# A change to a kernel

A Trainium2 kernel in Tile for eight cores. Each change is traced through the code before it is run; then its result is given, and at the end why.

## The inputs

From the reference program:

~~~python
kernel_name = 'mk_vit_tower_postln_d1_tok_img768_r4_ba472e'
~~~

The reference program's inputs, by name, type and shape, before any split over the cores:

~~~text
x: bfloat16 [16, 3, 112, 112]
L0_tok_W: bfloat16 [192, 768]
L0_tok_b: bfloat16 [192]
L0_attn_Wq: bfloat16 [192, 192]
L0_attn_Wk: bfloat16 [192, 192]
L0_attn_Wv: bfloat16 [192, 192]
L0_attn_Wu: bfloat16 [192, 192]
L0_attn_Wg: bfloat16 [36, 192]
L0_attn_Wo: bfloat16 [192, 192]
L0_attn_prior_mu: bfloat16 [1, 1, 12, 16]
L0_attn_prior_log_tau: bfloat16 [1, 1, 12, 1]
L0_ffn_gate_weight: bfloat16 [16, 192]
L0_ffn_Wg: bfloat16 [16, 768, 192]
L0_ffn_Wu: bfloat16 [16, 768, 192]
L0_ffn_Wd: bfloat16 [16, 192, 768]
L0_ffn_Ws_g: bfloat16 [384, 192]
L0_ffn_Ws_u: bfloat16 [384, 192]
L0_ffn_Ws_d: bfloat16 [192, 384]
~~~

## The kernel

This version passes the check below.

~~~python
import ml_dtypes
import numpy as np
import concourse.bass as bass
from concourse import mybir
from concourse.mybir import AluOpType as A, ActivationFunctionType as F, AxisListType as AX
M8 = ("core_a", "core_b", "hbm")
NT = 98
MT = 113
H = 12
D = 192
TP = 112
NC = 7
NA = NC * TP
NB = 112
ACT_CH = ((0, 2, 4, 6), (0, 2, 4))
def input_shard_spec():
    return {
        "x": (M8, None, None, None),
        "L0_ffn_gate_weight": (M8, None),
        "L0_ffn_Wg": (M8, None, None),
        "L0_ffn_Wu": (M8, None, None),
        "L0_ffn_Wd": (M8, None, None),
    }
def _tables():
    L, dh = 49, 16
    row = np.arange(MT)
    img = (row >= 64).astype(int)
    t = row - 64 * img
    valid = t < L
    t = np.where(valid, t, 0)
    same = (img[:, None] == img[None, :]) & valid[:, None] & valid[None, :]
    causal = (same & (t[:, None] <= t[None, :])).astype(np.float64)
    causal[~valid, ~valid] = 1.0
    block = same.astype(np.float64) / L
    n = np.where(valid, t + 1, 1).astype(np.float64)
    dmat = block - np.where(same, causal, 0.0) / n[None, :]
    cen = np.where(same, np.eye(MT), 0.0) - block
    inv = 1.0 / 10000.0 ** (np.arange(0, dh, 2, dtype=np.float32) / np.float32(dh))
    ang = np.arange(L, dtype=np.float32)[:, None] * inv[None, :].astype(np.float32)
    cos = np.repeat(np.cos(ang), 2, axis=-1)[t]
    sin = np.repeat(np.sin(ang), 2, axis=-1)[t]
    sgn = np.concatenate([-np.ones(8), np.ones(8)])
    sin = sin * sgn[None, :]
    cols, parts = {}, []
    off = 0
    def add(name, a):
        nonlocal off
        a = np.asarray(a, dtype=np.float32)
        full = np.zeros((MT, a.shape[1]), np.float32)
        full[: a.shape[0]] = a
        cols[name] = (off, off + a.shape[1])
        off += a.shape[1]
        parts.append(full)
    add("ident", np.eye(MT))
    add("causal", causal)
    add("dmat", dmat)
    add("cen", cen)
    add("n", n[:, None])
    add("rn", (1.0 / n)[:, None])
    add("nepsrn", (-1e-12 / n)[:, None])
    w = TP * (NC - np.arange(NC))
    for e in range(2):
        kap = np.array([0.5 if q in ACT_CH[e] else 1.0 for q in range(NC)])
        cr = np.zeros((MT, 8))
        cr[0, :NC] = kap * (w - 1) + 0.5 * TP * np.array([sum(1 for r in ACT_CH[e] if r < q) for q in range(NC)])
        add(f"nkap{e}", np.tile(-kap, (MT, 1)))
        add(f"cst{e}", cr)
    tab = np.concatenate(parts, axis=1)
    bt = np.zeros((128, MT + 2 * D + 96 + 32), np.float32)
    bt[:MT, 0:MT] = causal
    for c in range(2):
        bt[:96, MT + c * D + c * 96:MT + c * D + c * 96 + 96] = np.eye(96)
    hb = np.arange(96) // 16
    bt[:96, MT + 2 * D:MT + 2 * D + 96] = np.eye(96) - (hb[:, None] == hb[None, :]) / 16.0
    bt[:MT, MT + 2 * D + 96:MT + 2 * D + 112] = cos
    bt[:MT, MT + 2 * D + 112:] = sin
    b16 = ml_dtypes.bfloat16
    return np.ascontiguousarray(tab), cols, bt.astype(b16), np.eye(128, dtype=np.float32).astype(b16)
def kernel(tc, ins, outs):
    nc = tc.nc
    bf, f32, i32 = mybir.dt.bfloat16, mybir.dt.float32, mybir.dt.int32
    V, S, P, T, Y = nc.vector, nc.scalar, nc.gpsimd, nc.tensor, nc.sync
    tab_np, cols, bt_np, id_np = _tables()
    tab_d = nc.inline_tensor(tab_np, name="tab")
    bt_d = nc.inline_tensor(bt_np, name="bt")
    id_d = nc.inline_tensor(id_np, name="idn")
    groups = [list(range(8))]
    ET = mybir.EngineType
    with tc.sbuf_pool(name="sb", bufs=1) as sb, tc.sbuf_pool(name="rot", bufs=2) as rot, \
            tc.psum_pool(name="pw", bufs=1) as pw, tc.psum_pool(name="fl", bufs=1) as fl, tc.psum_pool(name="pm", bufs=2) as pm, \
            tc.psum_pool(name="pb", bufs=4) as pb, tc.manual_schedule(engines={ET.PE, ET.Activation, ET.DVE}):
        xs = sb.tile([42, 1792], bf, name="xs")
        Y.dma_start(out=xs[:], in_=ins["x"].rearrange("n c (i pi) w -> (n c i) (pi w)", pi=16))
        wt_in = sb.tile([96, 2, 2, 384], bf, name="wt_in")
        wtv = ins["L0_tok_W"].rearrange("(a p) (g k) -> g p a k", p=96, g=2)
        idt = sb.tile([128, 128], bf, name="idt")
        S.dma_start(out=wt_in[:, 0], in_=wtv[0])
        Y.dma_start(out=idt[:], in_=id_d[:])
        S.dma_start(out=wt_in[:, 1], in_=wtv[1])
        S.preload_act_table_set("natural_log_exp_and_others")
        bcol = sb.tile([96, 2], bf, name="bcol")
        P.dma_start(out=bcol[:], in_=ins["L0_tok_b"].rearrange("(a p) -> p a", p=96))
        wq_in = sb.tile([96, 4, 2, D], bf, name="wq_in")
        def wload(i, nm):
            Y.dma_start(out=wq_in[:, i], in_=ins["L0_attn_" + nm].rearrange("(a p) d -> p a d", p=96))
        wload(0, "Wu")
        wload(1, "Wq")
        bt = sb.tile([128, bt_np.shape[1]], bf, name="bt")
        Y.dma_start(out=bt[:], in_=bt_d[:])
        wload(2, "Wk")
        tab = sb.tile([MT, tab_np.shape[1]], f32, name="tab")
        Y.dma_start(out=tab[:], in_=tab_d[:])
        wload(3, "Wv")
        def tb(name, p=MT):
            a, b = cols[name]
            return tab[0:p, a:b]
        identf = tb("ident")
        identb = idt[:]
        causb = bt[0:MT, 0:MT]
        idp = bt[0:96, MT:MT + 2 * D].rearrange("p (c d) -> p c d", c=2)
        cenw = bt[0:96, MT + 2 * D:MT + 2 * D + 96]
        cosb = bt[0:MT, MT + 2 * D + 96:MT + 2 * D + 112]
        sinb = bt[0:MT, MT + 2 * D + 112:MT + 2 * D + 128]
        wz = sb.tile([128, 512], bf, name="wz")
        V.memset(wz[:], 0.0)
        xr = sb.tile([42, 7, 256], bf, name="xr")
        xrv = xr[:].rearrange("p j (pi pj) -> p j pi pj", pi=16)
        xsv = xs[:].rearrange("p (pi j pj) -> p j pi pj", pi=16, j=7)
        V.tensor_copy(xrv[:, 0:5], xsv[:, 0:5])
        S.copy(xrv[:, 5:7], xsv[:, 5:7])
        bcf = sb.tile([96, 2], f32, name="bcf")
        hT = sb.tile([96, 2, 128], bf, name="hT")
        P.memset(hT[:].rearrange("p a (n t) -> p (a n) t", n=2)[:, :, 49:64], 0.0)
        lt = sb.tile([MT, H], bf, name="lt")
        P.dma_start(out=lt[:], in_=ins["L0_attn_prior_log_tau"].rearrange("a b h d -> (a b) (h d)").to_broadcast([MT, H]))
        mu = sb.tile([MT, D], bf, name="mu")
        P.dma_start(out=mu[:], in_=ins["L0_attn_prior_mu"].rearrange("a b h d -> (a b) (h d)").to_broadcast([MT, D]))
        wg_in = sb.tile([36, D], bf, name="wg_in")
        P.dma_start(out=wg_in[:], in_=ins["L0_attn_Wg"][:, :])
        gw_in = sb.tile([2, D], bf, name="gw_in")
        P.dma_start(out=gw_in[:], in_=ins["L0_ffn_gate_weight"][:, :])
        eg_in = sb.tile([128, 2, 6, D], bf, name="eg_in")
        eu_in = sb.tile([128, 2, 6, D], bf, name="eu_in")
        ed_in = sb.tile([96, 2, 2, 768], bf, name="ed_in")
        sg_in = sb.tile([128, 3, D], bf, name="sg_in")
        su_in = sb.tile([128, 3, D], bf, name="su_in")
        sd_in = sb.tile([96, 2, 384], bf, name="sd_in")
        wo_in = sb.tile([96, 2, D], bf, name="wo_in")
        def eload(e):
            Y.dma_start(out=eg_in[:, e], in_=ins["L0_ffn_Wg"][e].rearrange("(f p) d -> p f d", p=128))
            Y.dma_start(out=eu_in[:, e], in_=ins["L0_ffn_Wu"][e].rearrange("(f p) d -> p f d", p=128))
            Y.dma_start(out=ed_in[:, e], in_=ins["L0_ffn_Wd"][e].rearrange("(a p) f -> p a f", p=96))
        Y.dma_start(out=wo_in[:], in_=ins["L0_attn_Wo"].rearrange("(a p) d -> p a d", p=96))
        eload(0)
        eload(1)
        Y.dma_start(out=sg_in[:], in_=ins["L0_ffn_Ws_g"].rearrange("(f p) d -> p f d", p=128))
        Y.dma_start(out=su_in[:], in_=ins["L0_ffn_Ws_u"].rearrange("(f p) d -> p f d", p=128))
        Y.dma_start(out=sd_in[:], in_=ins["L0_ffn_Ws_d"].rearrange("(a p) f -> p a f", p=96))
        mxb = sb.tile([H, 2, 64], f32, name="mxb")
        P.memset(mxb[:], 0.0)
        cf0 = sb.tile([MT, 2, H, 3], f32, name="cf0")
        P.memset(cf0[:, 1, :, 2], 1.0)
        epst = sb.tile([128, 1], f32, name="epst")
        P.memset(epst[:], 1e-5)
        lnb = sb.tile([MT, 1], f32, name="lnb")
        P.memset(lnb[:], float(10.0 * np.log(2.0)))
        P.tensor_copy(bcf[:], bcol[:])
        qkp = sb.tile([MT, 24, 32], bf, name="qkp")
        P.memset(qkp[:, :, 16:32], 0.0)
        cfp = sb.tile([MT, 2, H, 32], bf, name="cfp")
        P.memset(cfp[:], 0.0)
        am = sb.tile([MT, 4, 3, 64], bf, name="am")
        P.memset(am[0:64, :, :, 49:64], 0.0)
        cau = sb.tile([MT, 49], bf, name="cau")
        P.tensor_copy(cau[0:64], causb[0:64, 0:49])
        P.tensor_copy(cau[64:MT], causb[64:MT, 64:MT])
        oneh = sb.tile([TP, 2, NC, NB], bf, name="oneh")
        P.memset(oneh[:], 0.0)
        for k in range(2):
            for q in range(NC):
                P.memset(oneh[:, k, q, q:q + 1], 1.0 if k == 0 else 0.5)
        cstw = sb.tile([1, 2, NB], f32, name="cstw")
        P.memset(cstw[:], 0.0)
        oner = sb.tile([1, TP], f32, name="oner")
        P.memset(oner[:], 1.0)
        slot_i = sb.tile([TP, NT], i32, name="slot_i")
        P.iota(slot_i[:], pattern=[[1, NT]], base=0, channel_multiplier=0)
        slot = sb.tile([TP, NT], bf, name="slot")
        P.tensor_copy(slot[:], slot_i[:])
        idx = sb.tile([TP, NC, TP], i32, name="idx")
        P.iota(idx[:], pattern=[[-1, NC], [-NC, TP]], base=1023, channel_multiplier=0)
        idxc = sb.tile([TP, NC], i32, name="idxc")
        P.iota(idxc[:], pattern=[[-1, NC]], base=1023, channel_multiplier=-NC)
        hT_all = sb.tile([96, 2, 8, NT], bf, name="hT_all")
        h_all = sb.tile([TP, NC, D], bf, name="h_all")
        STr = [sb.tile([NT, 8, NT], bf, name=f"STr{e}") for e in range(2)]
        oer = [sb.tile([NT, 8, D], bf, name=f"oer{e}") for e in range(2)]
        o_all = sb.tile([112, 7 * D], bf, name="o_all")
        egT = sb.tile([96, 2, 2, 768], bf, name="egT")
        euT = sb.tile([96, 2, 2, 768], bf, name="euT")
        edT = sb.tile([128, 2, 6, D], bf, name="edT")
        sgT = sb.tile([96, 2, 384], bf, name="sgT")
        suT = sb.tile([96, 2, 384], bf, name="suT")
        sdT = sb.tile([128, 3, D], bf, name="sdT")
        def bank(shape, pool):
            return (fl if pool is None else pool).tile(shape, bf, name="pt", tag="fl" if pool is None else "wt" if pool is pw else "big")
        def gu_fill(src, dst, e, a, pool=None):
            pt = bank([96, 768], pool)
            for f in range(6):
                T.transpose(pt[:, f * 128:(f + 1) * 128], src[:, e, f, a * 96:(a + 1) * 96], identb)
            return lambda cp: cp(dst[:, e, a], pt[:])
        def d_tr(src, dst, pool):
            pt = bank([128, 3, D], pool)
            for f in range(3):
                for a in range(2):
                    T.transpose(pt[:, f, a * 96:(a + 1) * 96], src[:, a, f * 128:(f + 1) * 128], identb[0:96, 0:96])
            return lambda cp: cp(dst, pt[:])
        def d_fill(e, q, pool=None):
            return d_tr(ed_in[:, e, :, q * 384:(q + 1) * 384], edT[:, e, q * 3:q * 3 + 3], pool)
        def sd_fill(pool=None):
            return d_tr(sd_in, sdT[:], pool)
        def s_fill(src, dst, pool=None):
            pt = bank([96, 2, 384], pool)
            for a in range(2):
                for f in range(3):
                    T.transpose(pt[:, a, f * 128:(f + 1) * 128], src[:, f, a * 96:(a + 1) * 96], identb)
            return lambda cp: cp(dst[:], pt[:])
        woT = sb.tile([96, 2, D], bf, name="woT")
        def wo_fill():
            pt = bank([96, 2, D], None)
            for a in range(2):
                for b in range(2):
                    T.transpose(pt[:, b, a * 96:(a + 1) * 96], wo_in[:, a, b * 96:(b + 1) * 96], identb[0:96, 0:96])
            return lambda cp: cp(woT[:], pt[:])
        gwb = sb.tile([96, 2, 2, TP], bf, name="gwb")
        gwc = sb.tile([96, 2, 2], bf, name="gwc")
        def gw_fill():
            pg = bank([96, 2, 2], None)
            for a in range(2):
                T.transpose(pg[:, a], gw_in[:, a * 96:(a + 1) * 96], identb[0:2, 0:2])
            def ev(cp):
                cp(gwc[:], pg[:])
                P.tensor_copy(gwb[:], gwc[:].unsqueeze(3).to_broadcast([96, 2, 2, TP]))
            return ev
        VC, SC = V.tensor_copy, S.copy
        def busy(n, cols=512, pool=fl, tag="fl"):
            pt = pool.tile([128, 512], f32, name="pt", tag=tag)
            for _ in range(n):
                T.matmul(pt[:, 0:cols], wz[:, 0:128], wz[:, 0:cols], start=True, stop=True)
        busy(6, 512, pw, "wt")
        wT = sb.tile([128, 6, D], bf, name="wT")
        xT = sb.tile([128, 2, 7, 42], bf, name="xT")
        aT = sb.tile([96, 2, 612], bf, name="aT")
        vT = sb.tile([96, 2, D], bf, name="vT")
        def w_tr(g, cp):
            pt = pb.tile([128, 3, D], bf, name="pt", tag="big")
            for c in range(3):
                for a in range(2):
                    T.transpose(pt[:, c, a * 96:(a + 1) * 96], wt_in[:, g, a][:, c::3], identb[0:96, 0:96])
            cp(wT[:, g * 3:(g + 1) * 3], pt[:])
        def x_tr(g, cp):
            pt = pb.tile([128, 7, 42], bf, name="ptx", tag="big")
            for j in range(7):
                T.transpose(pt[:, j], xr[:, j, g * 128:(g + 1) * 128], identb[0:42, 0:42])
            cp(xT[:, g], pt[:])
        def a_tr(i, pool, tag, cp):
            pt = pool.tile([96, 2, D], bf, name="pt", tag=tag)
            for a in range(2):
                for b in range(2):
                    T.transpose(pt[:, b, a * 96:(a + 1) * 96], wq_in[:, i, a, b * 96:(b + 1) * 96], identb[0:96, 0:96])
            cp(aT[:, :, i * D:(i + 1) * D], pt[:])
        x_tr(0, VC)
        x_tr(1, SC)
        w_tr(0, VC)
        w_tr(1, VC)
        a_tr(0, pw, "wt", SC)
        tau = sb.tile([MT, H], f32, name="tau")
        V.tensor_scalar(tau[:], lt[:], -50.0, 30.0, A.max, A.min)
        S.activation(tau[:], tau[:], F.Exp)
        taumu = sb.tile([MT, D], bf, name="taumu")
        V.tensor_tensor(taumu[:].rearrange("p (h d) -> p h d", h=H), mu[:].rearrange("p (h d) -> p h d", h=H),
                        tau[:].unsqueeze(2).to_broadcast([MT, H, 16]), A.mult)
        xTv = xT[:].rearrange("p g j (n c i) -> p g c n i j", n=2, c=3)
        ph = [pm.tile([96, NT], f32, name=f"ph{a}", tag="sm") for a in range(2)]
        for g in range(2):
            for a in range(2):
                for c in range(3):
                    T.matmul(ph[a][:], wT[:, g * 3 + c, a * 96:(a + 1) * 96], xTv[:, g, c], start=(g == 0 and c == 0), stop=(g == 1 and c == 2))
        for a in range(2):
            V.tensor_tensor(hT[:, a].rearrange("p (n t) -> p n t", n=2)[:, :, 0:49], ph[a][:].rearrange("p (n t) -> p n t", n=2),
                            bcol[:, a:a + 1].unsqueeze(2).to_broadcast([96, 2, 49]), A.add)
        hTf = sb.tile([96, 2, NT], f32, name="hTf")
        hTc = sb.tile([96, 2, NT], bf, name="hTc")
        hTl = sb.tile([96, 2, NT], bf, name="hTl")
        def proj(ps, w, c0, c1):
            for a in range(2):
                T.matmul(ps, hT[:, a, 0:MT], w[:, a, c0:c1], start=(a == 0), stop=(a == 1))
        a_tr(1, fl, "fl", SC)
        pu = pb.tile([MT, D], f32, name="pu", tag="big")
        proj(pu[:], aT, 0, 192)
        u = sb.tile([MT, D], bf, name="u")
        V.tensor_copy(u[:], pu[:])
        for a in range(2):
            S.activation(hTf[:, a], ph[a][:], F.Identity, bias=bcf[:, a:a + 1])
        P.tensor_copy(hTc[:], hTf[:])
        P.tensor_tensor(hTl[:], hTf[:], hTc[:], A.subtract)
        rden = sb.tile([MT, H], f32, name="rden")
        V.tensor_scalar(rden[:], tau[:], tb("n"), -4.0, A.add, A.mult)
        V.reciprocal(rden[:], rden[:])
        pqk = pb.tile([MT, 24, 16], f32, name="pqk", tag="big")
        a_tr(2, pw, "wt", SC)
        proj(pqk[:, 0:12].rearrange("p a b -> p (a b)"), aT, 192, 384)
        pus = pb.tile([MT, D], f32, name="pus", tag="big")
        T.matmul(pus[:], causb, u[:], start=True, stop=False)
        T.matmul(pus[:], identb[0:MT, 0:MT], taumu[:], start=False, stop=True)
        proj(pqk[:, 12:24].rearrange("p a b -> p (a b)"), aT, 384, 576)
        qkb = sb.tile([MT, 24, 16], bf, name="qkb")
        S.copy(qkb[:], pqk[:])
        prod = sb.tile([MT, H, 16], f32, name="prod")
        V.tensor_tensor(prod[:].rearrange("p a b -> p (a b)"), pus[:], u[:], A.mult)
        sraw = sb.tile([MT, H], f32, name="sraw")
        V.tensor_reduce(sraw[:], prod[:], AX.X, A.add)
        ep = sb.tile([MT, 2, H], f32, name="ep")
        V.tensor_tensor(ep[:, 1], sraw[:], rden[:], A.mult)
        pt = pw.tile([96, 2, D], f32, name="ptv", tag="wt")
        for a in range(2):
            for b in range(2):
                T.matmul(pt[:, b, a * 96:(a + 1) * 96], wq_in[:, 3, a, b * 96:(b + 1) * 96], cenw, start=True, stop=True)
        S.copy(vT[:], pt[:])
        pt = fl.tile([96, 2, 36], bf, name="pt", tag="fl")
        for b in range(2):
            T.transpose(pt[:, b], wg_in[:, b * 96:(b + 1) * 96], identb[0:36, 0:36])
        S.copy(aT[:, :, 576:612], pt[:])
        busy(2, 512, pm, "sm")
        psT = pb.tile([H, MT], f32, name="psT", tag="big")
        T.transpose(psT[:], ep[:, 1], identf)
        busy(1, 512, pm, "sm")
        pe = fl.tile([MT, H], f32, name="pe", tag="fl")
        T.matmul(pe[:], identf, ep[:, 1], start=True, stop=False)
        qk = sb.tile([MT, 24, 16], bf, name="qk")
        t2 = sb.tile([MT, 24, 16], bf, name="t2")
        V.tensor_tensor(t2[:, :, 0:8], qkb[:, :, 8:16], sinb[:, 0:8].unsqueeze(1).to_broadcast([MT, 24, 8]), A.mult)
        V.tensor_tensor(t2[:, :, 8:16], qkb[:, :, 0:8], sinb[:, 8:16].unsqueeze(1).to_broadcast([MT, 24, 8]), A.mult)
        P.tensor_tensor(qk[:], qkb[:], cosb.unsqueeze(1).to_broadcast([MT, 24, 16]), A.mult)
        mx = sb.tile([H, 2], f32, name="mx")
        V.tensor_reduce(mx[:, 0:1], psT[:, 0:49], AX.X, A.max, negate=True)
        V.tensor_reduce(mx[:, 1:2], psT[:, 64:113], AX.X, A.max, negate=True)
        V.tensor_copy(mxb[:, :, 0:49], mx[:].unsqueeze(2).to_broadcast([H, 2, 49]))
        pvg = pb.tile([MT, 228], f32, name="pvg", tag="big")
        proj(pvg[:, 0:36], aT, 576, 612)
        busy(1, 512, pm, "sm")
        T.matmul(pe[:], mxb[:].rearrange("h n l -> h (n l)")[:, 0:MT], identf[0:H, 0:H], start=False, stop=True)
        proj(pvg[:, 36:228], vT, 0, 192)
        eg = sb.tile([MT, H, 2], f32, name="eg")
        S.activation(ep[:, 0], pe[:], F.Exp)
        V.tensor_tensor(qkp[:, :, 0:16], qk[:], t2[:], A.add)
        sq = sb.tile([MT, 24, 16], f32, name="sq")
        S.activation(sq[:], qkp[:, :, 0:16], F.Square)
        S.activation(eg[:], pvg[:, 0:36].rearrange("p (h g) -> p h g", g=3)[:, :, 0:2], F.Exp, scale=-1.0)
        pst = pm.tile([MT, 60], f32, name="pst", tag="sm")
        ep2 = ep[:].rearrange("p a h -> p (a h)")
        ptq = pw.tile([128, 6, 128], bf, name="ptq", tag="wt")
        for g in range(6):
            T.transpose(ptq[:, g, 0:MT], qkp[:, g * 4:(g + 1) * 4].rearrange("p a b -> p (a b)"), identb[0:MT, 0:MT])
        T.matmul(pst[:, 0:12], tb("causal"), ep[:, 0], start=True, stop=True)
        T.matmul(pst[:, 12:36], tb("dmat"), ep2, start=True, stop=True)
        T.matmul(pst[:, 36:60], tb("cen"), ep2, start=True, stop=True)
        ss = sb.tile([MT, 24], f32, name="ss")
        ra = sb.tile([MT, H], f32, name="ra")
        nrm = sb.tile([MT, 24], f32, name="nrm")
        sig = sb.tile([MT, H, 2], f32, name="sig")
        bet0 = sb.tile([MT, H], f32, name="bet0")
        qkT = sb.tile([128, 6, MT], bf, name="qkT")
        ev_a = gu_fill(eg_in, egT, 0, 0)
        P.tensor_scalar(eg[:], eg[:], 1.0, None, A.add)
        for e in range(2):
            P.tensor_copy(cstw[:, e, 0:8], tb(f"cst{e}", 1))
        S.copy(qkT[:], ptq[:, :, 0:MT])
        V.tensor_reduce(ss[:], sq[:], AX.X, A.add)
        V.tensor_scalar(ra[:], pst[:, 0:12], 1e-12, None, A.add)
        V.tensor_scalar(ss[:], ss[:], 1e-24, float(2.0 ** 20), A.max, A.mult)
        V.reciprocal(ra[:], ra[:])
        V.reciprocal(sig[:], eg[:])
        V.tensor_copy(cf0[:, 1, :, 0:2], pst[:, 36:60].rearrange("p (a h) -> p h a", a=2))
        V.tensor_tensor(bet0[:], sig[:, :, 0], sig[:, :, 1], A.subtract)
        S.activation(nrm[:], ss[:], F.Ln)
        S.activation(nrm[:], nrm[:], F.Exp, scale=-0.5, bias=lnb[:])
        vc = sb.tile([MT, H, 16], bf, name="vc")
        S.copy(vc[:].rearrange("p h d -> p (h d)"), pvg[:, 36:228])
        def scores(src, b):
            pq = pb.tile([MT, 3, 49], f32, name="pq", tag="big")
            for g in range(3):
                for lo, hi in ((0, 64), (64, MT)):
                    T.matmul(pq[lo:hi, g], src[32 * b:32 * b + 32, 3 + g, lo:hi], src[32 * b:32 * b + 32, g, lo:lo + 49],
                             start=True, stop=True)
            return pq
        qkm = sb.tile([MT, 4, 3, 49], bf, name="qkm")
        pqs = [scores(qkT, b) for b in range(4)]
        busy(3, 512, pm, "sm")
        ev_a(SC)
        ev = wo_fill()
        ev(SC)
        bet = cf0[:, 0, :, 1]
        al = cf0[:, 0, :, 0]
        V.tensor_tensor(al, ra[:], sig[:, :, 1], A.mult)
        V.tensor_scalar(bet, bet0[:], tb("rn"), None, A.mult)
        g2 = sb.tile([MT, H], f32, name="g2")
        g1 = sb.tile([MT, H], f32, name="g1")
        V.scalar_tensor_tensor(g1[:], pst[:, 12:24], tb("nepsrn"), al, A.add, A.mult)
        V.tensor_tensor(g2[:], pst[:, 24:36], bet, A.mult)
        V.tensor_tensor(cf0[:, 0, :, 2], g1[:], g2[:], A.add)
        V.tensor_tensor(cfp[:].rearrange("p c h f -> p (c h) f")[:, :, 0:3], cf0[:].rearrange("p c h f -> p (c h) f"),
                        nrm[:].unsqueeze(2).to_broadcast([MT, 24, 3]), A.mult)
        def mask(b):
            V.tensor_tensor(qkm[:, b], pqs[b][:], cau[:].unsqueeze(1).to_broadcast([MT, 3, 49]), A.mult)
        mask(0)
        mask(1)
        ptc = pw.tile([128, 6, 128], bf, name="ptc", tag="wt")
        for g in (3, 4, 5, 0, 1, 2):
            T.transpose(ptc[:, g, 0:MT], cfp[:, g // 3, (g % 3) * 4:(g % 3) * 4 + 4].rearrange("p a b -> p (a b)"), identb[0:MT, 0:MT])
        cT = sb.tile([128, 6, MT], bf, name="cT")
        V.tensor_copy(cT[:], ptc[:, :, 0:MT])
        mask(2)
        mask(3)
        ev = gu_fill(eg_in, egT, 0, 1)
        ev(SC)
        for b in range(4):
            pq = scores(cT, b)
            V.tensor_tensor(am[:, b, :, 0:49], pq[:], qkm[:, b], A.mult)
        busy(2, 512, pm, "sm")
        po = pm.tile([MT, H, 16], f32, name="po", tag="sm")
        for b in range(4):
            for g in range(3):
                h = g * 4 + b
                T.matmul(po[0:64, h], am[0:49, b, g, 0:64], vc[0:49, h], start=True, stop=True)
                T.matmul(po[64:MT, h], am[64:MT, b, g, 0:49], vc[64:MT, h], start=True, stop=True)
        px = pm.tile([NT, D], f32, name="px", tag="sm")
        for a in range(2):
            T.matmul(px[:], hTc[:, a], idp[:, a], start=(a == 0), stop=False)
            T.matmul(px[:], hTl[:, a], idp[:, a], start=False, stop=False)
        ev = gu_fill(eu_in, euT, 0, 0)
        ev_su = s_fill(su_in, suT, pb)
        busy(2, 512, pb, "big")
        osq = sb.tile([MT, H, 16], f32, name="osq")
        S.activation(osq[:], po[:], F.Square)
        ovar = sb.tile([MT, H], f32, name="ovar")
        V.tensor_reduce(ovar[:], osq[:], AX.X, A.add)
        S.activation(ovar[:], ovar[:], F.Ln, scale=1.0 / 16.0, bias=epst[0:MT])
        S.activation(ovar[:], ovar[:], F.Exp, scale=-0.5)
        on = sb.tile([MT, H, 16], bf, name="on")
        V.tensor_tensor(on[:], po[:], ovar[:].unsqueeze(2).to_broadcast([MT, H, 16]), A.mult)
        ev(SC)
        ev_su(SC)
        pto = pw.tile([96, 2, 128], bf, name="pto", tag="wt")
        onf = on[:].rearrange("p a b -> p (a b)")
        for a in range(2):
            T.transpose(pto[:, a, 0:MT], onf[:, a * 96:(a + 1) * 96], identb[0:MT, 0:MT])
        ev_sd = sd_fill(pb)
        oT = sb.tile([96, 2, NT], bf, name="oT")
        V.tensor_copy(oT[:].rearrange("p a (n t) -> p a n t", n=2), pto[:].rearrange("p a (n t) -> p a n t", n=2)[:, :, :, 0:49])
        ev_sd(VC)
        for a in range(2):
            T.matmul(px[:], oT[:, a], woT[:, a], start=False, stop=(a == 1))
        evs = [gw_fill()]
        evs[0](SC)
        evs = [d_fill(0, 0, pb), gu_fill(eu_in, euT, 0, 1, pb)]
        def layernorm(src, dst, nm):
            st = sb.tile([NT, 6], f32, name="st" + nm)
            V.bn_stats(st[:], src)
            mv = sb.tile([NT, 2], f32, name="mv" + nm)
            V.bn_aggr(mv[:], st[:])
            rs = sb.tile([NT, 1], f32, name="rs" + nm)
            S.activation(rs[:], mv[:, 1:2], F.Ln, bias=epst[0:NT])
            S.activation(rs[:], rs[:], F.Exp, scale=-0.5)
            cx = sb.tile([NT, D], f32, name="cx" + nm)
            V.tensor_scalar(cx[:], src, mv[:, 0:1], None, A.subtract)
            S.activation(dst, cx[:], F.Copy, scale=rs[:])
        h1 = sb.tile([NT, D], bf, name="h1")
        layernorm(px[:], h1[:], "a")
        S.preload_act_table_set("silu_and_others")
        busy(3, 512, pm, "sm")
        pth = pw.tile([96, 2, NT], bf, name="pth", tag="wt")
        for a in range(2):
            T.transpose(pth[:, a], h1[:, a * 96:(a + 1) * 96], identb[0:NT, 0:NT])
        h1T = sb.tile([96, 2, NT], bf, name="h1T")
        V.tensor_copy(h1T[:], pth[:])
        with tc.collective(replica_groups=groups, shared_outs=[hT_all[:], h_all[:]], sems=2) as cc:
            s1, s2 = cc.sems
            cc.remote_dma_broadcast_einops(hT_all[:], h1T[:], remote_sem=s1, repeat="R p c t -> S p c R t")
            cc.remote_dma_broadcast_einops(h_all[:], h1[:], remote_sem=s2, repeat="R (a b) f -> S (R a) b f", sizes={"a": 14, "b": 7})
            cc.wait_inc(s1, 16, acquire=[hT_all[:]])
            cc.wait_inc(s2, 16, acquire=[h_all[:]])
        def ffn_mm(ps, w, x, f0):
            for f in range(3):
                for a in range(2):
                    T.matmul(ps[:, f], w[:, a, (f0 + f) * 128:(f0 + f + 1) * 128], x[:, a], start=(a == 0), stop=(a == 1))
        evs[0](SC)
        evs[1](VC)
        ev = d_fill(0, 1, pb)
        ev(SC)
        ev = gu_fill(eg_in, egT, 1, 0)
        ev(VC)
        ev = gu_fill(eg_in, egT, 1, 1, pb)
        ev(SC)
        ev = gu_fill(eu_in, euT, 1, 0, pb)
        ev(VC)
        Lk = sb.tile([TP, 2, NA], i32, name="Lk")
        Lci = sb.tile([TP, 2, NC], i32, name="Lci")
        Lc = Lci[:].bitcast(f32)
        acc = sb.tile([TP, 2, NC], f32, name="acc")
        rank = sb.tile([TP, 2, NC], f32, name="rank")
        Sm = sb.tile([TP, 2, NC, NT], bf, name="Sm")
        xeT = sb.tile([96, 2, 2, NT], bf, name="xeT")
        hv = [hT_all[:, a].rearrange("p r t -> p (r t)").rearrange("p (r b) -> p b r", b=NC) for a in range(2)]
        halves = ((0, 4), (4, 7))
        idf1 = identf[0:1, 0:1]
        pLc, pc, G, pS = {}, {}, {}, {}
        def key_mm(e, i):
            b0, b1 = halves[i]
            pl = pb.tile([TP, (b1 - b0) * TP], f32, name="pl", tag="big")
            for a in range(2):
                T.matmul(pl[:], gwb[:, a, e], hv[a][:, b0:b1], start=(a == 0), stop=(a == 1))
            return pl
        def key_ev(e, i, pl):
            b0, b1 = halves[i]
            V.scalar_tensor_tensor(Lk[:, e, b0 * TP:b1 * TP], pl[:].bitcast(i32), -1024,
                                   idx[:, b0:b1].rearrange("p b r -> p (b r)"), A.bitwise_and, A.bitwise_or)
        def keys(e, which=(0, 1)):
            for i in which:
                key_ev(e, i, key_mm(e, i))
        def key_cols():
            plc = pm.tile([TP, 2, NC], f32, name="plc", tag="sm")
            for b in range(NC):
                for a in range(2):
                    T.matmul(plc[:, :, b], hv[a][:, b], gwc[:, a], start=(a == 0), stop=(a == 1))
            V.scalar_tensor_tensor(Lci[:], plc[:].bitcast(i32), -1024, idxc[:].unsqueeze(1).to_broadcast([TP, 2, NC]),
                                   A.bitwise_and, A.bitwise_or)
        def compare(e, r):
            Lf = Lk[:, e].bitcast(f32)
            w = NA - r * TP
            g = rot.tile([TP, w], bf, name=f"G{r}")
            if r in ACT_CH[e]:
                S.activation(g[:], Lf[:, NA - w:], F.Sign, scale=-1.0, bias=Lc[:, e, r:r + 1], accum_out=acc[:, e, r:r + 1])
            else:
                V.tensor_scalar(g[:], Lf[:, NA - w:], Lc[:, e, r:r + 1], 0.0, A.is_lt, A.add, accum_out=acc[:, e, r:r + 1])
            G[e, r] = g
        def colstart(e):
            pc[e] = pm.tile([TP, NB], f32, name="pc", tag="sm")
            T.matmul(pc[e][:], oner[:], cstw[:, e], start=True, stop=False)
        def colsum(e, r, stop=False):
            k = 1 if r in ACT_CH[e] else 0
            for q in range(r + 1, NC):
                T.matmul(pc[e][:], G[e, r][:, (q - r) * TP:(q - r + 1) * TP], oneh[:, k, q], start=False, stop=stop and q == NC - 1)
        tmp = [sb.tile([TP, NC], f32, name=f"tmp{e}") for e in range(2)]
        def rows(e):
            V.tensor_tensor(tmp[e][:], acc[:, e], tb(f"nkap{e}", TP), A.mult)
        def ranks(e):
            V.tensor_tensor(rank[:, e], tmp[e][:], pc[e][:, 0:NC], A.add)
        def select(e, r0, r1):
            V.tensor_tensor(Sm[:, e, r0:r1], slot[:].unsqueeze(1).to_broadcast([TP, r1 - r0, NT]),
                            rank[:, e, r0:r1].unsqueeze(2).to_broadcast([TP, r1 - r0, NT]), A.is_equal)
        def gather(e):
            px2 = pm.tile([96, 2, NT], f32, name="px2", tag="sm")
            for a in range(2):
                for r in range(NC):
                    T.matmul(px2[:, a], h_all[:, r, a * 96:(a + 1) * 96], Sm[:, e, r], start=(r == 0), stop=(r == NC - 1))
            return px2
        oe = [sb.tile([NT, D], bf, name=f"oe{e}") for e in range(2)]
        ST = [sb.tile([NT, 8, NT], bf, name=f"ST{e}") for e in range(2)]
        sc = [sb.tile([NT, 1], f32, name=f"sc{e}") for e in range(2)]
        act = [sb.tile([128, 6, NT], bf, name=f"act{e}") for e in range(2)]
        def score(e):
            pls = pm.tile([NT, 1], f32, name="pls", tag="sm")
            for a in range(2):
                T.matmul(pls[:], xeT[:, e, a], gwb[:, a, e, 0:1], start=(a == 0), stop=(a == 1))
            S.activation(sc[e][:], pls[:], F.Tanh, scale=0.5)
            P.tensor_scalar(sc[e][:], sc[e][:], 1.0, 0.5, A.add, A.mult)
        def ffn_up(e, q):
            pgt = pb.tile([128, 3, NT], f32, name="pgt", tag="big")
            put = pb.tile([128, 3, NT], f32, name="put", tag="big")
            ffn_mm(pgt, egT[:, e], xeT[:, e], q * 3)
            ffn_mm(put, euT[:, e], xeT[:, e], q * 3)
            return pgt, put
        def ffn_half(ps, w, e, q):
            ffn_mm(ps, w[:, e], xeT[:, e], q * 3)
        def ffn_act(e, q, pgt, put):
            sgt = rot.tile([128, 3, NT], bf, name="sgt")
            S.activation(sgt[:], pgt[:], F.Silu)
            V.tensor_tensor(act[e][:, q * 3:q * 3 + 3], put[:], sgt[:], A.mult)
        def sel_tr(e):
            pS[e] = (fl if e else pw).tile([NT, NC, TP], bf, name="pS", tag="fl" if e else "wt")
            for r in range(NC):
                T.transpose(pS[e][:, r], Sm[:, e, r], identb[0:TP, 0:TP])
        def sel_copy(e, cp):
            cp(ST[e][:].rearrange("p s t -> p (s t)").rearrange("p (r b) -> p b r", b=NC), pS[e][:])
        def down_mm(e, pd, q):
            for f in range(3 * q, 3 * q + 3):
                T.matmul(pd[:], act[e][:, f], edT[:, e, f], start=(f == 0), stop=(f == 5))
        def ffn_down(e):
            pd = pm.tile([NT, D], f32, name="pd", tag="sm")
            down_mm(e, pd, 0)
            down_mm(e, pd, 1)
            V.tensor_scalar(oe[e][:], pd[:], sc[e][:], None, A.mult)
        def send(sem, dst, src, **kw):
            cc.remote_dma_broadcast_einops(dst[:], src[:], remote_sem=sem, **kw)
            cc.wait_inc(sem, 16, acquire=[dst[:]])
        with tc.collective(replica_groups=groups, shared_outs=[STr[0][:], STr[1][:], oer[0][:], oer[1][:], o_all[:]], sems=5) as cc:
            s_st, s_oe, s_o = cc.sems[0:2], cc.sems[2:4], cc.sems[4]
            keys(0)
            key_cols()
            ev = gu_fill(eu_in, euT, 1, 1)
            ev(SC)
            keys(1)
            ev_a = d_fill(1, 0)
            ev_b = d_fill(1, 1, pb)
            ev_sg = s_fill(sg_in, sgT, pw)
            compare(0, 0)
            compare(0, 1)
            for r in range(2, NC):
                compare(0, r)
            colstart(0)
            for r in (0, 2, 1, 4, 3):
                colsum(0, r)
            colsum(0, 5, True)
            colstart(1)
            compare(1, 5)
            rows(0)
            for r in (6, 0, 2, 4):
                compare(1, r)
            ranks(0)
            select(0, 0, 4)
            select(0, 4, NC)
            compare(1, 1)
            compare(1, 3)
            rows(1)
            colsum(1, 5)
            colsum(1, 0)
            px2 = gather(0)
            S.copy(xeT[:, 0], px2[:])
            ev_sg(SC)
            ev_b(SC)
            colsum(1, 2)
            colsum(1, 4)
            colsum(1, 1)
            p0 = [pb.tile([128, 3, NT], f32, name=n, tag="big") for n in ("pgt", "put")]
            ffn_half(p0[0], egT, 0, 0)
            colsum(1, 3, True)
            ranks(1)
            select(1, 0, 4)
            select(1, 4, NC)
            ffn_half(p0[1], euT, 0, 0)
            ffn_act(0, 0, *p0)
            ev_a(SC)
            sel_tr(0)
            p1 = ffn_up(0, 1)
            ffn_act(0, 1, *p1)
            px2 = gather(1)
            S.copy(xeT[:, 1], px2[:])
            sel_copy(0, SC)
            send(s_st[0], STr[0], ST[0], rearrange="R p S f -> S p R f")
            sel_tr(1)
            sel_copy(1, VC)
            send(s_st[1], STr[1], ST[1], rearrange="R p S f -> S p R f")
            p0 = ffn_up(1, 0)
            ffn_act(1, 0, *p0)
            score(0)
            score(1)
            p1 = ffn_up(1, 1)
            ffn_act(1, 1, *p1)
            ffn_down(0)
            send(s_oe[0], oer[0], oe[0], repeat="R p f -> S p R f")
            ffn_down(1)
            send(s_oe[1], oer[1], oe[1], repeat="R p f -> S p R f")
            hs = sb.tile([128, 3, NT], bf, name="hs")
            pgt = pb.tile([128, 3, NT], f32, name="pgt", tag="big")
            put = pb.tile([128, 3, NT], f32, name="put", tag="big")
            ffn_mm(pgt, sgT, h1T, 0)
            ffn_mm(put, suT, h1T, 0)
            sgt = rot.tile([128, 3, NT], bf, name="sgt")
            S.activation(sgt[:], pgt[:], F.Silu)
            V.tensor_tensor(hs[:], put[:], sgt[:], A.mult)
            S.preload_act_table_set("natural_log_exp_and_others")
            pz = pm.tile([NT, D], f32, name="pz", tag="sm")
            T.matmul(pz[:], identb[0:NT, 0:NT], h1[:], start=True, stop=False)
            for f in range(3):
                T.matmul(pz[:], hs[:, f], sdT[:, f], start=False, stop=False)
            for r in range(8):
                T.matmul(pz[:], STr[0][:, r], oer[0][:, r], start=False, stop=False)
            for r in range(8):
                T.matmul(pz[:], STr[1][:, r], oer[1][:, r], start=False, stop=(r == 7))
            of = sb.tile([NT, D], bf, name="of")
            layernorm(pz[:], of[:], "b")
            cc.remote_dma_broadcast_einops(o_all[:].rearrange("p (b f) -> p b f", b=7), of[:], remote_sem=s_o,
                                           repeat="R (a b) f -> S (R a) b f", sizes={"a": 14, "b": 7})
            cc.wait_inc(s_o, 16, acquire=[o_all[:]])
        Y.dma_start(out=outs[0].rearrange("n l d -> (n l d)").rearrange("(p f) -> p f", p=112), in_=o_all[:])
~~~

## The check

Each version is built for the chip and then run in the instruction-level simulator with its race detector on. The run must end, and the outputs must be finite and agree with the reference within bounds. A version can fail by a data race, a semaphore race, a deadlock, NaN or inf, wrong values, a read of memory that it has not written, or a refusal by the build. The simulator fills memory that was never written with NaN and refuses most reads of bytes that still belong to an earlier tile. Tile gives a tile its slot at its first write; tiles of one tag take their slots in the order in which the code first writes them, while other ready work may be reordered; a deadlock over slots is found when the kernel is built.

## Change 1, to the kernel above

~~~diff
--- before.py
+++ after.py
@@ -11,7 +11,7 @@
 TP = 112
 NC = 7
 NA = NC * TP
-NB = 112
+NB = 96
 ACT_CH = ((0, 2, 4, 6), (0, 2, 4))
 def input_shard_spec():
     return {
@@ -181,7 +181,7 @@
                 P.memset(oneh[:, k, q, q:q + 1], 1.0 if k == 0 else 0.5)
         cstw = sb.tile([1, 2, NB], f32, name="cstw")
         P.memset(cstw[:], 0.0)
-        oner = sb.tile([1, TP], f32, name="oner")
+        oner = sb.tile([1, 128], f32, name="oner")
         P.memset(oner[:], 1.0)
         slot_i = sb.tile([TP, NT], i32, name="slot_i")
         P.iota(slot_i[:], pattern=[[1, NT]], base=0, channel_multiplier=0)
@@ -191,6 +191,10 @@
         P.iota(idx[:], pattern=[[-1, NC], [-NC, TP]], base=1023, channel_multiplier=0)
         idxc = sb.tile([TP, NC], i32, name="idxc")
         P.iota(idxc[:], pattern=[[-1, NC]], base=1023, channel_multiplier=-NC)
+        gt = [[sb.tile([TP, NA - r * TP + 16], bf, name=f"G{e}{r}") for r in range(NC)] for e in range(2)]
+        for e in range(2):
+            for r in range(NC):
+                P.memset(gt[e][r][:, NA - r * TP:], 0.0)
         hT_all = sb.tile([96, 2, 8, NT], bf, name="hT_all")
         h_all = sb.tile([TP, NC, D], bf, name="h_all")
         STr = [sb.tile([NT, 8, NT], bf, name=f"STr{e}") for e in range(2)]
@@ -483,7 +487,7 @@
         for a in range(2):
             T.transpose(pth[:, a], h1[:, a * 96:(a + 1) * 96], identb[0:NT, 0:NT])
         h1T = sb.tile([96, 2, NT], bf, name="h1T")
-        V.tensor_copy(h1T[:], pth[:])
+        V.tensor_copy(h1T[:].rearrange("p c (b a) -> p c b a", b=NC), pth[:].rearrange("p c (a b) -> p c b a", b=NC))
         with tc.collective(replica_groups=groups, shared_outs=[hT_all[:], h_all[:]], sems=2) as cc:
             s1, s2 = cc.sems
             cc.remote_dma_broadcast_einops(hT_all[:], h1T[:], remote_sem=s1, repeat="R p c t -> S p c R t")
@@ -504,6 +508,8 @@
         ev(SC)
         ev = gu_fill(eu_in, euT, 1, 0, pb)
         ev(VC)
+        ev = gu_fill(eu_in, euT, 1, 1)
+        ev(SC)
         Lk = sb.tile([TP, 2, NA], i32, name="Lk")
         Lci = sb.tile([TP, 2, NC], i32, name="Lci")
         Lc = Lci[:].bitcast(f32)
@@ -511,15 +517,15 @@
         rank = sb.tile([TP, 2, NC], f32, name="rank")
         Sm = sb.tile([TP, 2, NC, NT], bf, name="Sm")
         xeT = sb.tile([96, 2, 2, NT], bf, name="xeT")
-        hv = [hT_all[:, a].rearrange("p r t -> p (r t)").rearrange("p (r b) -> p b r", b=NC) for a in range(2)]
+        hv = [hT_all[:, c].rearrange("p r (b a) -> p b r a", b=NC) for c in range(2)]
         halves = ((0, 4), (4, 7))
         idf1 = identf[0:1, 0:1]
-        pLc, pc, G, pS = {}, {}, {}, {}
+        pc, G, pS = {}, {}, {}
         def key_mm(e, i):
             b0, b1 = halves[i]
             pl = pb.tile([TP, (b1 - b0) * TP], f32, name="pl", tag="big")
             for a in range(2):
-                T.matmul(pl[:], gwb[:, a, e], hv[a][:, b0:b1], start=(a == 0), stop=(a == 1))
+                T.matmul(pl[:].rearrange("p (b r a) -> p b r a", b=b1 - b0, r=8), gwb[:, a, e], hv[a][:, b0:b1], start=(a == 0), stop=(a == 1))
             return pl
         def key_ev(e, i, pl):
             b0, b1 = halves[i]
@@ -538,24 +544,23 @@
         def compare(e, r):
             Lf = Lk[:, e].bitcast(f32)
             w = NA - r * TP
-            g = rot.tile([TP, w], bf, name=f"G{r}")
+            g = gt[e][r][:, 0:w]
             if r in ACT_CH[e]:
-                S.activation(g[:], Lf[:, NA - w:], F.Sign, scale=-1.0, bias=Lc[:, e, r:r + 1], accum_out=acc[:, e, r:r + 1])
+                S.activation(g, Lf[:, NA - w:], F.Sign, scale=-1.0, bias=Lc[:, e, r:r + 1], accum_out=acc[:, e, r:r + 1])
             else:
-                V.tensor_scalar(g[:], Lf[:, NA - w:], Lc[:, e, r:r + 1], 0.0, A.is_lt, A.add, accum_out=acc[:, e, r:r + 1])
-            G[e, r] = g
+                V.tensor_scalar(g, Lf[:, NA - w:], Lc[:, e, r:r + 1], 0.0, A.is_lt, A.add, accum_out=acc[:, e, r:r + 1])
         def colstart(e):
-            pc[e] = pm.tile([TP, NB], f32, name="pc", tag="sm")
+            pc[e] = pm.tile([128, NB], f32, name="pc", tag="sm")
             T.matmul(pc[e][:], oner[:], cstw[:, e], start=True, stop=False)
         def colsum(e, r, stop=False):
             k = 1 if r in ACT_CH[e] else 0
             for q in range(r + 1, NC):
-                T.matmul(pc[e][:], G[e, r][:, (q - r) * TP:(q - r + 1) * TP], oneh[:, k, q], start=False, stop=stop and q == NC - 1)
+                T.matmul(pc[e][:], gt[e][r][:, (q - r) * TP:(q - r) * TP + 128], oneh[:, k, q], start=False, stop=stop and q == NC - 1)
         tmp = [sb.tile([TP, NC], f32, name=f"tmp{e}") for e in range(2)]
         def rows(e):
             V.tensor_tensor(tmp[e][:], acc[:, e], tb(f"nkap{e}", TP), A.mult)
         def ranks(e):
-            V.tensor_tensor(rank[:, e], tmp[e][:], pc[e][:, 0:NC], A.add)
+            V.tensor_tensor(rank[:, e], tmp[e][:], pc[e][0:TP, 0:NC], A.add)
         def select(e, r0, r1):
             V.tensor_tensor(Sm[:, e, r0:r1], slot[:].unsqueeze(1).to_broadcast([TP, r1 - r0, NT]),
                             rank[:, e, r0:r1].unsqueeze(2).to_broadcast([TP, r1 - r0, NT]), A.is_equal)
@@ -608,8 +613,6 @@
             s_st, s_oe, s_o = cc.sems[0:2], cc.sems[2:4], cc.sems[4]
             keys(0)
             key_cols()
-            ev = gu_fill(eu_in, euT, 1, 1)
-            ev(SC)
             keys(1)
             ev_a = d_fill(1, 0)
             ev_b = d_fill(1, 1, pb)
@@ -678,7 +681,8 @@
             ffn_mm(put, suT, h1T, 0)
             sgt = rot.tile([128, 3, NT], bf, name="sgt")
             S.activation(sgt[:], pgt[:], F.Silu)
-            V.tensor_tensor(hs[:], put[:], sgt[:], A.mult)
+            V.tensor_tensor(hs[:].rearrange("p f (a b) -> p f b a", b=NC), put[:].rearrange("p f (b a) -> p f b a", b=NC),
+                            sgt[:].rearrange("p f (b a) -> p f b a", b=NC), A.mult)
             S.preload_act_table_set("natural_log_exp_and_others")
             pz = pm.tile([NT, D], f32, name="pz", tag="sm")
             T.matmul(pz[:], identb[0:NT, 0:NT], h1[:], start=True, stop=False)
~~~

### Trace

1. The hunks, in order.
   - `NB` 112 → 96: narrows `oneh` [112,2,7,NB] bf16, `cstw` [1,2,NB] f32 and the `pc` tiles.
   - `oner` goes from [1,112] to [1,128] f32.
   - Fourteen `gt` tiles in `sb`, named `G{e}{r}`, width `NA - r*TP + 16`; GpSimd zeroes the last 16 columns.
   - The `h1T` copy permutes its 98 columns.
   - `gu_fill(eu_in, euT, 1, 1)` and its `ev(SC)` move ahead of the second collective (tag "fl").
   - `hv` becomes a 4-D view; `pLc` is dropped; the `key_mm` output is viewed as (b r a).
   - `compare` writes `gt`; `pc` becomes [128,96] in "sm"; `colsum` reads 128 columns; `ranks` reads rows 0:TP.
   - The `hs` product un-permutes.

2. `NB`. `oneh[:, k, q, q:q + 1]` writes column q ≤ 6, below 96. `cstw[:, e, 0:8]` is inside 96. `ranks` reads `pc[e][0:TP, 0:NC]`, columns 0..6. The memsets of `oneh` and `cstw` cover the whole tiles. `nkap` and `cst` do not depend on `NB`. This closes.

3. `colstart`: lhsT `oner[:]` [1,128], rhs `cstw[:, e]` [1,96], output [128,96] f32 = 384 bytes per partition, inside one 2 KiB bank. `P.memset(oner[:], 1.0)` covers all 128 entries. With start=True it writes all 128 rows × 96 columns, so every later accumulating matmul adds onto written elements. The Trainium skill's PSUM page says a write without `first_mm` accumulates where the bit is set; the first matmul sets it for exactly the columns used afterwards.

4. `colsum` bounds. The slice is `(q - r) * TP:(q - r) * TP + 128`.
   - r=0: q=1 reads 112:240; q=3 reads 336:464; q=6 reads 672:800. The tile width is 784+16=800.
   - r=3: q=6 reads 336:464; the width is 448+16=464.
   - r=5: q=6 reads 112:240; the width is 224+16=240.
   - r=6: no iteration.
   
   The largest end is (6-r)*112+128 = 784-112r+16, the width exactly, so nothing runs out of bounds.

5. Are all those bytes written? `compare` writes `gt[e][r][:, 0:w]`, w = 784-112r, and the memset writes `NA - r * TP:`, which starts at w. The two are disjoint and together cover the tile. In a middle trip (r=0, q=3) columns 448..463 are the next block's comparison values, finite (0/1 or −1/0/1). They become output rows 112..127 of `pc`. Does anything read those rows? `ranks` is the sole reader and takes 0:TP. Rows 0..111 get the same columns as before. Zero padding only reaches rows ≥112 as well, so the sums are unchanged.

6. Order of compares and colsums. For e=0 all seven compares precede the colsums 0,2,1,4,3,5. For e=1: compare 5, 6, 0, 2, 4, 1, 3, and then colsum 5, 0, 2, 4, 1, 3. Each `compare(1, r)` precedes its `colsum(1, r)` in the code. `G[e, r]` no longer exists; is it still read? `colsum` was its reader and now uses `gt`. `pLc` has no remaining use. The GpSimd memsets carry tracked dependencies to PE. GpSimd does not touch PSUM here.

7. Slots and space. The earlier `G{r}` had two rotating slots each: 3136 columns × 2 B × 2 = 12544 B. Now: 800+688+576+464+352+240+128 = 3248 columns × 2 B × 2 = 12992 B, +448. `oneh` loses 14×16×2 = 448 B, `cstw` loses 128 B and `oner` gains 64 B. The net change is −64 B, and each `gt` size is a multiple of 32 B. The names differ per e and r, as with `STr{e}` in the same bufs=1 pool, and each is used once, so no slot wait arises.

8. `h1T` permutation. `(b a)` with b=7 gives a=14. Destination column b*14+a takes source column a*7+b. Examples: token 0 → column 0; token 1 (a=0,b=1) → column 14; token 50 (a=7,b=1) → column 21; token 97 (a=13,b=6) → 97. Both views are [96,2,7,14], partition plus three dims. The PSUM source is bf16 at step 7, and reads may start at any element-aligned address by the Trainium skill's PSUM page. The destination is SBUF, so the narrow-PSUM-write warning does not apply.

9. `hT_all` receives `h1T` unchanged in shape, [96,2,8,98]. `hv[c]` is [96,7,8,14] with strides b:14, r:98, a:1. Element (b,r,a) is rank r, token a*7+b. The earlier view gave flat (r*98 + t) = R*7 + b with R = r*14+a, the same element. `idx` is 1023−b−7R over (b,R), and `idxc` uses partition R, so tie-breaking still matches. `h_all` comes from the natural `h1` by "S (R a) b f", a=14: row R, block b. It agrees.

10. `key_mm`: the output view "p (b r a)" with b=4, r=8 gives a=14 over 448 columns, and b=3 gives 336; each is below 512 f32 and contiguous. The moving operand has three free dims that do not merge. Is that legal? The patch-embedding matmul already streams `xTv[:, g, c]` with n, i, j strides 21, 1, 42, also three unmerged dims. The element counts are equal, and the four-pair layout is not exceeded.

11. `key_cols`: `hv[a][:, b]` is now [96,8,14] as the stationary operand, with strides 98 and 1, where it was a single step-7 run of 112. Shape question: output `plc[:, :, b]` is [112,2], and 8×14=112 columns in order R=r*14+a, so the rows land as `idxc` expects. Every other stationary operand in the kernel is one run. The Trainium skill's SBUF page describes an operand as a start address plus up to four step/count pairs, and the TensorE page describes a 3-D pattern for the weights in DoubleRow. The instruction can therefore carry this one. Whether the builder flattens the free dims of lhsT itself cannot be seen in the printed lines; a refusal there is a residual risk without a supporting line.

12. The moved fill. "fl" has one slot. Writes there around this point: `gu_fill(eg_in, egT, 1, 0)` evacuated by `ev(VC)`, then the moved fill evacuated by `ev(SC)`, then `d_fill(1, 0)` evacuated by `ev_a(SC)`. The PE transposes of the moved fill wait only on the VC copy, coded earlier. `d_fill(1, 0)` waits on the SC copy, also earlier. The intervening `gu_fill(eu_in, euT, 1, 0, pb)` uses "big" and is evacuated at once. `ev` is overwritten only after each call. No cycle appears. `euT[:, 1, 1]` is still written before `ffn_up(1, 0)` reads it, and `euT` is not a shared output.

13. The "sm" tag: the order is unchanged, as `plc`, `pc` 0, `pc` 1, and then the first `px2`. With two slots, `pc[1]` waits on the release of `plc`. The first `px2` waits for `pc[0]`, last read in `ranks(0)`, which comes before `gather(0)` in the code. The new `pc` still takes one bank, so no new wait forms.

14. Other readers of `h1T`. The shared expert uses `h1T` as moving operand in `ffn_mm`, so `pgt` and `put` have permuted columns b*14+a. `sgt` keeps that order. The product writes `hs` through "(a b) -> b a": column a*7+b receives permuted column b*14+a. That inverts step 8: column 14 returns to token 1. The views are all [128,3,7,14]; the inputs are one PSUM and one SBUF tensor, and the output is SBUF bf16, which is legal for VectorE. `sdT` then uses `hs[:, f]` in natural order beside `h1[:]` and `STr`. `sel_copy` depends on `Sm` with R and b, unchanged.

15. Weighing. Values, bounds, slots and space all close. The riskiest new access is the 128-column read of `gt`, closed by `P.memset(gt[e][r][:, NA - r * TP:], 0.0)` together with `pc[e][0:TP, 0:NC]`. What remains is the two-dim stationary operand of step 11, possibly a builder refusal. The forecast is a pass.

Verdict before the run: it passes the check (chance of passing: 86 in 100).

### Result

The version was refused by the build.

~~~text
AssertionError: matmul: the stationary operand (lhsT) lowers to [[1568, 96], [98, 8], [1, 14]], which must be a [K, M] pattern with exactly one free dimension (got 3 dims including the partition dim); slice or rearrange lhsT so its free dims merge (the compiler back end: "RHS AP can only have one free dimension")
~~~

## Trying a fix

Step 11: in `key_cols`, `hv[a][:, b]` is the lhsT `[[1568, 96], [98, 8], [1, 14]]`; its 8 ranks of 14 cannot merge. A repair can supply 112 consecutive columns in the order r*14+a. Staging them locally keeps the permuted `h1T` for `key_mm`.

~~~diff
--- before.py
+++ after.py
@@ -519,4 +519,5 @@
         xeT = sb.tile([96, 2, 2, NT], bf, name="xeT")
         hv = [hT_all[:, c].rearrange("p r (b a) -> p b r a", b=NC) for c in range(2)]
+        hcol = sb.tile([96, 2, NC, TP], bf, name="hcol")
         halves = ((0, 4), (4, 7))
         idf1 = identf[0:1, 0:1]
@@ -536,8 +537,10 @@
                 key_ev(e, i, key_mm(e, i))
         def key_cols():
+            for c, cp in ((0, VC), (1, SC)):
+                cp(hcol[:, c].rearrange("p b (r a) -> p b r a", r=8), hv[c])
             plc = pm.tile([TP, 2, NC], f32, name="plc", tag="sm")
             for b in range(NC):
                 for a in range(2):
-                    T.matmul(plc[:, :, b], hv[a][:, b], gwc[:, a], start=(a == 0), stop=(a == 1))
+                    T.matmul(plc[:, :, b], hcol[:, a, b], gwc[:, a], start=(a == 0), stop=(a == 1))
             V.scalar_tensor_tensor(Lci[:], plc[:].bitcast(i32), -1024, idxc[:].unsqueeze(1).to_broadcast([TP, 2, NC]),
                                    A.bitwise_and, A.bitwise_or)
~~~

`hcol[:, a, b]` is one run of 112 columns in the order `idxc` expects, and the bf16 copies keep the values exact. Each copy has three free dims, as the new `h1T` copy has. `hcol` adds 7*112*2*2 = 3136 bytes per partition, which the printed tiles leave room for. The copies sit before `plc` takes its slot, so no cycle arises. What remains is a fault further on that the refusal hid. Chance of passing: 88 in 100.

The patched version passed the check.

The run confirms that the build accepts `hcol[:, a, b]` and that values, order and space hold; the patched version was not run on a chip. The patch cures the fault for the check and keeps the permuted `h1T`. It gives up the direct read of `hT_all` in `key_cols`: its matmuls now wait for two copies, at 3136 bytes per partition. Pointing `hv` itself at a staged tile, with the copies moved ahead of `keys(0)`, might serve `key_mm` too; no run here tries that.

## Why change 1 failed

The rule comes from the message: a stationary operand must have exactly one free dimension. Two dimensions merge when inner count times inner step equals the outer step. Before the change the tokens of one block stood at step 7, and 14·7 = 98, so rank and token formed one dimension of 112. The change set that step to 1, and 14·1 is not 98.

On a chip. The build refuses this version, so no program exists and nothing reaches a chip.

The trace in hindsight. Step 11 reached the right operand with the right strides and then cleared it: "The instruction can therefore carry this one." It took the general operand encoding and the 3-D weights pattern of DoubleRow, an explicit FP8 mode, as licence for a plain bf16 stationary operand. Neither states that.

The same step had noted that every other stationary operand is a single run. The printed code sharpened that: the earlier `hv` was flattened through `"p r t -> p (r t)"` before the split, which works as one dimension per slice only while the steps fit. That lost merge deserved the verdict instead of a "residual risk".

Step 10 argued legality for the moving operand from `xTv`, which says nothing of the stationary one. Step 15 called the `gt` read the riskiest new access, although it held that read closed and left only the refused operand open, and it still forecast a pass. The space sums of step 7 and the bounds of step 4 recount correctly.

To carry over. When a re-layout changes a view that matmuls share, find each use as `lhsT` and check that its free dimensions still merge into one (inner count times inner step equals the outer step). A multi-dimensional moving operand is no evidence for the stationary one.
